# A change to a kernel

A Trainium2 kernel in raw Bass. Each change is traced through the code before it is run; then its result is given, and at the end why.

## The inputs

The reference program's inputs, by name, type and shape:

~~~text
x: float32 [16, 112, 256]
ctx_1024: float32 [16, 375, 256]
L0_attn_Wq: float32 [256, 256]
L0_attn_bq: float32 [256]
L0_attn_Wk: float32 [256, 256]
L0_attn_bk: float32 [256]
L0_attn_Wv: float32 [256, 256]
L0_attn_bv: float32 [256]
L0_attn_Wo: float32 [256, 256]
L0_attn_bo: float32 [256]
L0_attn_relpos_table: float32 [128, 256]
L0_attn_ln_gamma: float32 [256]
L0_attn_ln_beta: float32 [256]
L0_attn_Wrk: float32 [256, 256]
L0_attn_brk: float32 [256]
L0_attn_Wrq: float32 [256, 256]
L0_attn_brq: float32 [256]
L0_xattn_Wq: float32 [256, 256]
L0_xattn_Wk: float32 [256, 256]
L0_xattn_Wv: float32 [256, 256]
L0_xattn_gru_wih: float32 [768, 256]
L0_xattn_gru_whh: float32 [768, 256]
L0_xattn_gru_bih: float32 [768]
L0_xattn_gru_bhh: float32 [768]
L0_xattn_slot_norm_w: float32 [256]
L0_xattn_input_norm_w: float32 [256]
L0_ffn_w_gate: float32 [704, 256]
L0_ffn_w_up: float32 [704, 256]
L0_ffn_w_down: float32 [256, 704]
~~~

## The kernel

This version passes the check below. Parts that the changes do not touch are left out, as marked.

~~~python
from contextlib import ExitStack
import concourse.bass as bass
from concourse import mybir
F32 = mybir.dt.float32
I32 = mybir.dt.int32
ALU = mybir.AluOpType
ACT = mybir.ActivationFunctionType
AX = mybir.AxisListType
P = 128
B, S, D = 16, 112, 256
NH, HD, WIN = 16, 16, 128
M_CTX = 375
I_FF = 704
T = B * S
KT = D // P
HH = NH // 2
BH = B * HH
LN_EPS = 1e-5
NEG = -1.0e30
def decoder_kernel(nc, a, out, debug=None):
    with ExitStack() as ctx:
        ident = ctx.enter_context(nc.sbuf_tensor("ident", [P, P], F32))
        x_tok = ctx.enter_context(nc.sbuf_tensor("x_tok", [S, B, D], F32))
        project_and_attend(nc, a, ident, x_tok)
        if debug == "attn":
            return dump(nc, out, x_tok)
# ... lines 27 to 29 left out
        with ExitStack() as inner:
            w = SlotWeights(nc, inner)
            join_and_fold(nc, a, ident, x_tok, x_T, w)
            if debug == "join":
                return dump(nc, out, x_tok)
            rounds(nc, a, ident, x_T, w, w_gu, w_dn)
        feed_forward(nc, ident, x_tok, x_T, w_gu, w_dn, out)
def after(eng, sem, count):
    if not (isinstance(count, int) and count <= 0):
        eng.wait_ge(sem, count)
def wait_apart(eng, settled, sem, count):
    if isinstance(count, int):
        after(eng, sem, count)
    else:
        count = eng.to_reg(count)
        eng.wait_ge(*settled)
        eng.wait_ge(sem, count)
def steps(eng, n, body, head=1, tail=0):
    for i in range(head):
        body(i)
    with eng.Fori(head, n - tail) as i:
        body(i)
    for i in range(n - tail, n):
        body(i)
def by_pairs(eng, step):
    for b in range(6):
        step(b, b % 2)
    with eng.Fori(3, B // 2 - 2) as n:
        step(2 * n, 0)
        step(2 * n + 1, 1)
    for b in range(B - 4, B):
        step(b, b % 2)
def exists(b):
    return not isinstance(b, int) or 0 <= b < B
# ... lines 64 to 82 left out
def quantise(eng, q, src, done, count, i, before=None):
    if i:
        eng.wait_ge(before or done, count)
    if i == 0:
        ins = eng.tensor_reduce(q.amax[:, :], blocks(src), AX.X, ALU.max, apply_absolute_value=True)
    elif i == 1:
        ins = eng.tensor_scalar(q.scale[:, :], q.amax[:, :], 1.0 / 6.0, 1e-12, ALU.mult, ALU.max)
    elif i == 2:
        ins = eng.reciprocal(q.inv[:, :], q.scale[:, :])
    elif i == 3:
        ins = eng.scalar_tensor_tensor(out=blocks(q.y[:, :]), in0=blocks(src), scalar=SHRINK, in1=over(q.inv, q.parts, q.nb),
                                       op0=ALU.mult, op1=ALU.mult)
    elif i == 4:
        ins = eng.tensor_scalar(q.m[:, :].bitcast(I32), q.y[:, :].bitcast(I32), EXPONENT, None, ALU.bitwise_and)
    elif i == 5:
        ins = eng.tensor_scalar(q.m[:, :], q.m[:, :], 1.0, MAGIC, ALU.max, ALU.mult)
# ... lines 99 to 103 left out
def row(v, parts):
    return v.rearrange("(o n) -> o n", o=1).broadcast_to([parts, v.shape[0]])
def dump(nc, out, t):
    with nc.semaphore("dump_sem") as s, nc.Block() as block:
        @block.sync
        def _(sp):
            sp.dma_start(out.rearrange("b s d -> s b d"), t[:, :, :]).then_inc(s, 16)
            sp.wait_ge(s, 16)
def project_and_attend(nc, a, ident, o_tok):
    with ExitStack() as ctx:
        def sb(name, shape, dt=F32):
            return ctx.enter_context(nc.sbuf_tensor(name, shape, dt))
        def sem(name):
            return ctx.enter_context(nc.semaphore(name))
        q_scr = nc.dram_tensor("q_scratch", [4, P, T], F32, kind="Internal").ap()
        qk_T = sb("qk_T", [P, 4, T])
        v_tok = sb("v_tok", [S, B, NH, HD + 1])
        rel_T = sb("rel_T", [P, 4, 240])
        head_mask = sb("head_mask", [P, HH])
        project(nc, a, ident, qk_T, v_tok, rel_T, head_mask, q_scr)
        attend(nc, ident, qk_T, v_tok, rel_T, head_mask, q_scr, o_tok)
def project(nc, a, ident, qk_T, v_tok, rel_T, head_mask, q_scr):
    PAIR = 2 * S
    NP = B // 2
    with ExitStack() as ctx:
        def sb(name, shape, dt=F32):
            return ctx.enter_context(nc.sbuf_tensor(name, shape, dt))
        def ps(name, shape):
            return ctx.enter_context(nc.psum_tensor(name, shape, F32))
        def sem(name):
            return ctx.enter_context(nc.semaphore(name))
# ... lines 135 to 172 left out
        def _(sp):
            def load(i, slot):
                sp.dma_start(x_in[:, slot], a["x"][bass.ds(2 * i, 2)].rearrange("b s d -> s b d")).then_inc(s_x[slot], 16)
            def store(i):
                sp.wait_ge(s_qke, i + 1)
                sp.dma_start(q_scr[:, :, bass.ds(i * PAIR, PAIR)].rearrange("k p t -> p k t"),
# ... lines 179 to 181 left out
            def two(n):
                for u in range(2):
                    sp.wait_ge(s_tr, 2 * n + u + 1)
                    load(2 * n + u + 2, u)
                    store(2 * n + u)
            steps(sp, NP // 2 - 1, two)
            store(NP - 2)
            store(NP - 1)
            sp.wait_ge(s_scr, 16 * NP)
        @block.gpsimd
        def _(pool):
            pool.memset(ident[:, :], 0.0).then_inc(s_id, 1)
# ... lines 194 to 198 left out
            pool.affine_select(out=ident[:, :], in_=ident[:, :], compare_op=ALU.not_equal, fill=1.0,
# ... lines 200 to 210 left out
        def _(act):
# ... lines 212 to 217 left out
            act.dma_start(v_bias[:, :], row(a["bv"], S)).then_inc(s_w, 16)
            act.dma_start(ln_gb[:, 0], row(a["ln_gamma"], P)).then_inc(s_tab, 16)
            act.dma_start(ln_gb[:, 1], row(a["ln_beta"], P)).then_inc(s_tab, 16)
# ... lines 221 to 225 left out
            act.copy(e_T[:, :, :, :].rearrange("p t k w -> p (t k w)"), tr_ps[:, 0, :]).then_inc(s_rele, 1)
# ... lines 227 to 233 left out
            def pairs(n):
                for u in range(2):
                    i = 2 * n + u
                    act.wait_ge(s_tr, i + 1)
                    after(act, s_mm, i - 1)
                    act.copy(x_T[:, u].rearrange("p k b s -> p (k b s)"), tr_ps[:, u, 0:2 * PAIR]).then_inc(s_te, 1)
            steps(act, NP // 2, pairs)
        @block.tensor
        def _(pe):
            pe.wait_ge(s_id, 2)
            pe.wait_ge(s_rel, 9)
            for t in range(2):
                for k in range(KT):
                    at = (t * KT + k) * P
                    mm = pe.transpose(tr_ps[:, 0, at:at + P], rel_e[:, t, k * P:(k + 1) * P], ident[:, :])
# ... lines 249 to 260 left out
            def turn(i, u, count):
                pe.wait_ge(s_x[u], 16 * count)
                after(pe, s_te, i - 1)
                for b in range(2):
                    for k in range(KT):
                        at = k * PAIR + b * S
                        mm = pe.transpose(tr_ps[:, u, at:at + S], x_in[:, u, b, k * P:(k + 1) * P], ident[0:S, 0:S])
                mm.then_inc(s_tr, 1)
            def multiply(i, u):
                pe.wait_ge(s_te, i + 1)
                after(pe, s_qke, i)
# ... lines 272 to 275 left out
                after(pe, s_ve, i)
# ... lines 277 to 281 left out
            def pairs(n, last=False):
                turn(2 * n + 1, 1, n + 1)
                multiply(2 * n, 0)
                if not last:
# ... lines 286 to 288 left out
            with pe.Fori(1, NP // 2 - 1) as n:
                pairs(n)
            pairs(NP // 2 - 1, last=True)
        @block.vector
        def _(dve):
# ... lines 294 to 302 left out
            for t in range(2):
                dve.tensor_scalar(rel_tab[:, t], rel_tab[:, t], rel_mv[:, t, 0:1], rel_rs[:, t:t + 1],
                                  ALU.subtract, ALU.mult).then_inc(s_rel, 1)
            dve.wait_ge(s_rel, 7)
            dve.tensor_tensor(rel_tab[:, :, :], rel_tab[:, :, :], ln_gb[:, 0:1].broadcast_to([P, 2, D]), ALU.mult).then_inc(s_rel, 1)
# ... lines 308 to 319 left out
            steps(dve, NP, pairs)
def attend(nc, ident, qk_T, v_tok, rel_T, head_mask, q_scr, o_tok):
# ... lines 322 to 324 left out
    with ExitStack() as ctx:
        def sb(name, shape, dt=F32):
            return ctx.enter_context(nc.sbuf_tensor(name, shape, dt))
        def ps(name, shape):
            return ctx.enter_context(nc.psum_tensor(name, shape, F32))
        def sem(name):
            return ctx.enter_context(nc.semaphore(name))
# ... lines 332 to 363 left out
        NT = B
        @block.vector
        def _(dve):
            def spreads(half, base, which):
                src = qk_T[:, 2 * which:2 * which + 2].rearrange("p f (b t) -> p f b t", b=B)[:, half]
                for c in range(NC):
                    g = base + c
                    after(dve, s_rm, g - 3)
                    dve.tensor_tensor(spread[:, c % 4].rearrange("p n (b h) -> p n b h", b=B),
                                      src[:, :, c * NB:(c + 1) * NB].rearrange("p b n -> p n b").unsqueeze(3).broadcast_to([P, NB, B, HH]),
                                      head_mask[:, :].unsqueeze(1).unsqueeze(1).broadcast_to([P, NB, B, HH]),
                                      ALU.mult).then_inc(s_sp, 1)
            def add(t, b, u):
                dve.wait_ge(s_log, t + 1)
                after(dve, s_pt, t - 1)
# ... lines 379 to 385 left out
            def neg_max(t, u):
                dve.wait_ge(s_max, t + 1)
                after(dve, s_exp, t - 1)
                dve.tensor_scalar(neg_top[:, u], top[:, u], -scale, None, ALU.mult).then_inc(s_neg, 1)
            def norm(t, b, half, u):
                dve.wait_ge(s_pv, t + 1)
                after(dve, s_o, t - 1)
                dve.reciprocal(inv[:, u], o_ps[0:S, u, 0:HH * (HD + 1)].rearrange("s (h d) -> s h d", h=HH)[:, :, HD]).then_inc(s_inv, 1)
                dve.wait_ge(s_inv, t + 1)
                dve.tensor_tensor(o_tok[:, b, bass.ds(half * P, P)].rearrange("s (h d) -> s h d", h=HH),
                                  o_ps[0:S, u, 0:HH * (HD + 1)].rearrange("s (h d) -> s h d", h=HH)[:, :, 0:HD],
                                  inv[:, u].unsqueeze(2).broadcast_to([S, HH, HD]), ALU.mult).then_inc(s_o, 1)
            def half_(half):
# ... lines 399 to 409 left out
                def two(n, last=False):
                    t = t0 + 2 * n
                    logits(t + 3, 2 * n + 3, 1)
                    norm(t, 2 * n, half, 0)
                    if not last:
                        logits(t + 4, 2 * n + 4, 0)
                    norm(t + 1, 2 * n + 1, half, 1)
                steps(dve, NT // 2 - 2, two)
                two(NT // 2 - 2, last=True)
                norm(t0 + NT - 2, NT - 2, half, 0)
                norm(t0 + NT - 1, NT - 1, half, 1)
# ... lines 421 to 423 left out
        def _(act):
            def relative(base, dst, half):
                for c in range(NC):
                    g = base + c
                    act.wait_ge(s_rm, g + 1)
                    act.copy(dst[:, c * NB:(c + 1) * NB].rearrange("s n m -> s (n m)"), big[0:S, c % 4, :]).then_inc(s_re, 1)
# ... lines 430 to 434 left out
            def evac(t, u):
                act.wait_ge(s_pt, t + 1)
                after(act, s_pv, t - 1)
                act.copy(prob_T[:, u].rearrange("s (k h) j -> s k (h j)", k=2), pt_ps[0:S, :, 0:4 * S]).then_inc(s_pte, 1)
            for half in range(2):
# ... lines 440 to 447 left out
                def two(n):
                    for u in range(2):
                        evac(t0 + 2 * n + u, u)
                        expo(t0 + 2 * n + 2 + u, u)
                steps(act, NT // 2 - 1, two)
# ... lines 453 to 455 left out
        def _(pool):
            for u in range(2):
                for h in range(HH):
                    pool.tensor_copy(rhs[0:S, u, h], ident[0:S, 0:S]).then_inc(s_one, 1)
            def stage(t, b, u):
                wait_apart(pool, (s_one, 2 * HH), s_log, t - 1)
                pool.tensor_copy(lhs[0:S, u], c2p[:, :, bass.ds(b * HH, HH)].rearrange("s i h -> s h i")).then_inc(s_stage, 1)
            for half in range(2):
# ... lines 464 to 470 left out
                def two(n):
                    for u in range(2):
                        stage(t0 + 2 * n + u, 2 * n + u, u)
                steps(pool, NT // 2, two)
        @block.sync
        def _(sp):
            def rows(t, b, half, u):
                after(sp, s_log, t - 1)
                for dst, f in ((lhs, half), (rhs, 2 + half)):
                    src = q_scr[f].rearrange("(h d) (b t) -> d h b t", d=HD, b=B)[:, :, b]
                    sp.dma_start(dst[S:P, u], src).then_inc(s_rows[u], 16)
            for half in range(2):
                def two(n):
                    for u in range(2):
                        rows(half * NT + 2 * n + u, 2 * n + u, half, u)
                steps(sp, NT // 2, two)
        @block.tensor
        def _(pe):
            def relative(base, which, half):
                for c in range(NC):
                    g = base + c
                    pe.wait_ge(s_sp, g + 1)
                    after(pe, s_re, g - 3)
# ... lines 494 to 499 left out
            def logits(t, u, count):
                pe.wait_ge(s_stage, t + 1)
                pe.wait_ge(s_rows[u], 32 * count)
                after(pe, s_add, t - 1)
# ... lines 504 to 507 left out
            def turn(t, u):
                pe.wait_ge(s_exp, t + 1)
                after(pe, s_pte, t)
                for h in range(HH):
                    mm = pe.transpose(pt_ps[0:S, h // 4, (h % 4) * S:(h % 4 + 1) * S], soft[:, u, h], ident[0:S, 0:S])
                mm.then_inc(s_pt, 1)
            def values(t, b, half, u):
                pe.wait_ge(s_pte, t + 1)
                after(pe, s_o, t - 1)
# ... lines 517 to 520 left out
            for half in range(2):
# ... lines 522 to 533 left out
                def two(n, last=False):
                    turn(t0 + 2 * n + 1, 1)
                    logits(t0 + 2 * n + 3, 1, half0 + n + 2)
                    values(t0 + 2 * n, 2 * n, half, 0)
                    turn(t0 + 2 * n + 2, 0)
                    if not last:
                        logits(t0 + 2 * n + 4, 0, half0 + n + 3)
                    values(t0 + 2 * n + 1, 2 * n + 1, half, 1)
                steps(pe, NT // 2 - 2, two)
                two(NT // 2 - 2, last=True)
                turn(t0 + NT - 1, 1)
                values(t0 + NT - 2, NT - 2, half, 0)
                values(t0 + NT - 1, NT - 1, half, 1)
class SlotWeights:
    def __init__(self, nc, ctx):
        def sb(name, shape):
            return ctx.enter_context(nc.sbuf_tensor(name, shape, F32))
        self.scores = sb("w_scores", [P, KT, D])
        self.gx = sb("w_gx", [P, KT, 3 * D])
        self.gh = sb("w_gh", [P, KT, 3 * D])
        self.b_rz = sb("b_rz", [P, 4])
        self.b_hn = sb("b_hn", [P, KT])
        self.b_in = sb("b_in", [P, KT])
        self.ones = sb("ones_mat", [P, P])
def join_and_fold(nc, a, ident, x_tok, x_T, w):
    NG = 6
    with ExitStack() as ctx:
        def sb(name, shape, dt=F32):
            return ctx.enter_context(nc.sbuf_tensor(name, shape, dt))
        def ps(name, shape):
            return ctx.enter_context(nc.psum_tensor(name, shape, F32))
        def sem(name):
# ... lines 566 to 576 stand in the diff
        in_row = sb("in_row", [P, D])
        bih = sb("bih", [P, NG])
        bhh = sb("bhh", [P, NG])
        neg_half = sb("neg_half", [S, 1])
        x_in = sb("x_again", [S, 2, D])
        o_st = sb("o_staged", [S, 2, D])
        o_T = sb("o_T", [P, 2, KT, S])
        y = sb("y", [S, 2, D])
        y_n = sb("y_normed", [S, 2, D])
        st = sb("y_stats", [S, 2, 6])
        mv = sb("y_mean_var", [S, 2, 2])
        rs = sb("y_rstd", [S, 2, 1])
        f_ps = ps("f_ps", [P, 3, 512])
# ... lines 590 to 598 stand in the diff
        s_x = [sem(f"x_again_in_{i}") for i in range(2)]
        s_st = sem("o_staged_done")
        s_ot = sem("o_transposed")
        s_ote = sem("o_T_ready")
        s_y = sem("wo_multiplied")
        s_xb = sem("x_plus_bo")
        s_ya = sem("y_added")
        s_bn = sem("y_stats_done")
        s_mv = sem("y_mean_var_done")
        s_rs = sem("y_rstd_done")
        s_var = sem("y_var_eps")
        s_yn = sem("y_normed_ready")
        s_cp = sem("x_tok_written")
        s_yt = sem("y_transposed")
        s_yte = sem("x_T_written")
        block = ctx.enter_context(nc.Block())
        @block.sync
# ... lines 616 to 621 stand in the diff
            sp.dma_start(bo[:, :], row(a["bo"], S)).then_inc(s_w, 16)
            with sp.Fori(0, B // 2 - 1) as n:
                for u in range(2):
                    sp.wait_ge(s_ya, 2 * n + u + 1)
                    load(2 * n + u + 2, u)
        @block.gpsimd
        def _(pool):
# ... lines 629 to 708 stand in the diff
                dve.wait_ge(s_ya, b + 1)
                dve.bn_stats(st[:, u], y[:, u]).then_inc(s_bn, 1)
                wait_apart(dve, (s_w, 32), s_bn, b + 1)
# ... lines 712 to 749 stand in the diff
                pe.wait_ge(s_st, b + 1)
                after(pe, s_ote, b)
                for k in range(KT):
                    mm = pe.transpose(ot_ps[:, k * S:(k + 1) * S], o_st[:, u, k * P:(k + 1) * P], ident[0:S, 0:S])
                mm.then_inc(s_ot, 1)
            def project_o(b, u):
                pe.wait_ge(s_ote, b + 1)
                after(pe, s_ya, b - 1)
                for k in range(KT):
                    mm = pe.matmul(y_ps[0:S, u, 0:D], o_T[:, u, k], wo[:, k], start=(k == 0), stop=(k == KT - 1))
                mm.then_inc(s_y, 1)
            def turn_y(b, u):
                pe.wait_ge(s_yn, b + 1)
                after(pe, s_yte, b)
                for k in range(KT):
# ... lines 765 to 783 stand in the diff
    GT = GB * S
    MT, MP = 3, M_CTX // 3
    CH = GB
    R = 3
    RMS_EPS = 1e-6
    with ExitStack() as ctx:
        def sb(name, shape, dt=F32):
            return ctx.enter_context(nc.sbuf_tensor(name, shape, dt))
        def ps(name, shape):
            return ctx.enter_context(nc.psum_tensor(name, shape, F32))
        def sem(name):
            return ctx.enter_context(nc.semaphore(name))
        cn = sb("ctx_rows", [MP, 2, GB * MT, D])
        c_T = sb("ctx_T", [P, 2, KT, GB * MT * MP])
        junk = sb("ctx_squares", [MP, CH, D])
        ssq = sb("ctx_ssq", [MP, 2, CH])
        rstd = sb("ctx_rstd", [MP, 2, CH])
        nhalf = sb("neg_halves", [MP, CH])
        eps = sb("sqrt_eps", [P, 1])
        sq = sb("h_squared", [P, KT, GT])
        rt = sb("h_rms", [P, GT])
        rsb = sb("h_scale", [P, GT])
        q_T = sb("slot_q_T", [P, KT, GT])
        ss = sb("scores", [MP, 2, MT, S])
        mx = sb("score_max", [MP, 2, MT])
        nmx = sb("score_neg_max", [MP, 2, MT])
        ex = sb("score_exp", [MP, 2, MT, S])
        sm = sb("score_sum", [MP, 2, MT])
        rsm = sb("score_rsum", [MP, 2, MT])
        at = sb("slot_attn", [MP, 2, MT, S])
        cs = sb("attn_colsum", [P, 2, S])
        up = sb("slot_update", [P, KT, GB, S])
# ... lines 816 to 866 left out
        def all_rounds(eng, one):
            with eng.Fori(0, G // 2) as gg:
                for c in range(2 * R):
                    one(6 * gg + c, 2 * gg + c // R, c // R, c % R)
# ... lines 871 to 874 left out
        def _(sp):
            def load(g, v):
                sp.dma_start(cn[:, v], ctx_rows[bass.ds(g * GB * M_CTX, GB * M_CTX)].rearrange("(t m) d -> m t d", m=MP)).then_inc(s_ctx[v], 16)
            load(0, 0)
            for i, name in enumerate(("w_gate", "w_up")):
                sp.dma_start(w_gu[:, i * WT:(i + 1) * WT], a[name].rearrange("(t r) d -> r t d", r=WR)).then_inc(s_w, 16)
            sp.dma_start(w_dn[:, :, :], a["w_down"].rearrange("(k p) i -> p k i", p=P)).then_inc(s_w, 16)
            with sp.Fori(0, G // 2) as gg:
                for v in range(2):
                    wait_apart(sp, (s_k, 2), s_h, (2 * gg + v) * R * KT + KT)
# ... lines 885 to 888 left out
        def _(pool):
# ... lines 890 to 892 left out
            def chunk(n, v, k, u):
                wait_apart(pool, (s_k, 2), s_csq, n + 1)
                pool.tensor_scalar(rstd[:, u], ssq[:, u], 1.0 / D, RMS_EPS, ALU.mult, ALU.add).then_inc(s_cvar, 1)
# ... lines 896 to 899 left out
                pool.tensor_tensor(t, t, rstd[:, u].unsqueeze(2).broadcast_to([MP, CH, D]), ALU.mult).then_inc(s_cn, 1)
# ... lines 901 to 904 left out
        def _(act):
            def chunk(n, v, k, u, count):
                act.wait_ge(s_ctx[v], 16 * count)
                after(act, s_crs, n - 1)
# ... lines 909 to 912 left out
            def turned(n, v, k):
                for i in range(2):
                    act.wait_ge(s_ct, 2 * n + i + 1)
                    act.copy(c_T[:, v, :, (k * CH + 2 * i) * MP:(k * CH + 2 * i + 2) * MP],
# ... lines 917 to 922 left out
            def one(rd, g, v, r):
                h = h_of(g)
                wait_apart(act, (s_k, 2), s_h, 2 * rd + KT)
                act.activation(sq[:, :, :], h, ACT.Square).then_inc(s_sq, 1)
                act.wait_ge(s_q, rd + 1)
                act.copy(q_T[:, :, :], gate[:, 1:3, 0:GT]).then_inc(s_qe, 1)
                act.wait_ge(s_ss, rd + 1)
                act.activation(rt[:, :], sc[:, 1, 0:GT], ACT.Sqrt, bias=eps[:, :]).then_inc(s_rt, 1)
                for k in range(KT):
                    act.wait_ge(s_hn, 2 * rd + k + 1)
                    act.activation(hn[:, k], gate[:, 3 if k == 0 else 0, 0:GT], ACT.Identity, scale=0.5,
                                   bias=w.b_hn[:, k:k + 1]).then_inc(s_hne, 1)
                for b in range(GB):
                    act.wait_ge(s_nm, GB * rd + b + 1)
                    for j in range(MT):
                        ins = act.activation(ex[:, b % 2, j], ss[:, b % 2, j], ACT.Exp,
                                             bias=nmx[:, b % 2, j:j + 1], accum_out=sm[:, b % 2, j:j + 1])
                    ins.then_inc(s_ex, 1)
                for k in range(KT):
                    act.wait_ge(s_r, 2 * rd + k + 1)
                    act.activation(tr[:, k], gate[:, 1 + k, 0:GT], ACT.Tanh, scale=0.5, bias=w.b_rz[:, k:k + 1]).then_inc(s_re, 1)
                chunk(rd + 3, 1 - v, r, (3 * v + r + 1) % 2, loads(v))
                for k in range(KT):
                    act.wait_ge(s_xne, 2 * rd + k + 1)
                    act.activation(tn[:, k], tn[:, k], ACT.Tanh, bias=w.b_in[:, k:k + 1]).then_inc(s_n, 1)
                for k in range(KT):
                    act.wait_ge(s_z, 2 * rd + k + 1)
                    act.activation(tz[:, k], sc[:, k, 0:GT], ACT.Tanh, scale=0.5,
                                   bias=w.b_rz[:, 2 + k:3 + k]).then_inc(s_ze, 1)
                turned(rd + 3, 1 - v, r)
            with act.Fori(0, G // 2) as gg:
                def loads(v):
                    return gg + 1 + v
                for c in range(2 * R):
                    one(6 * gg + c, 2 * gg + c // R, c // R, c % R)
        @block.vector
        def _(dve):
            def weight_piece(rd, gg, c):
# ... lines 961 to 968 left out
                dve.tensor_tensor(blocks(piece), blocks(q.y[:, :]), over(q.scale, q.parts, q.nb), ALU.mult).then_inc(s_qw, 1)
            def one(rd, g, v, r, gg):
# ... lines 971 to 973 left out
                def softmax(b):
# ... lines 975 to 977 left out
                    dve.tensor_tensor(ss[:, u], sc[0:MP, u, 0:MT * S].rearrange("m (j s) -> m j s", j=MT),
                                      rsb[0:MP, b * S:(b + 1) * S].unsqueeze(1).broadcast_to([MP, MT, S]), ALU.mult).then_inc(s_ssc, 1)
# ... lines 980 to 982 left out
                    dve.tensor_scalar(nmx[:, u], mx[:, u], -1.0, None, ALU.mult).then_inc(s_nm, 1)
                def attn(b):
# ... lines 985 to 989 left out
                    dve.tensor_tensor(at[:, u], ex[:, u], rsm[:, u].unsqueeze(2).broadcast_to([MP, MT, S]), ALU.mult).then_inc(s_at, 1)
                def update(b):
# ... lines 992 to 998 left out
                    dve.tensor_tensor(up[:, :, b], u_ps[:, u, 0:KT * S].rearrange("p (k s) -> p k s", k=KT),
                                      cs[:, u].unsqueeze(1).broadcast_to([P, KT, S]), ALU.mult).then_inc(s_upe, 1)
# ... lines 1001 to 1014 left out
                for k in range(KT):
                    dve.wait_ge(s_re, 2 * rd + k + 1)
                    dve.wait_ge(s_hne, 2 * rd + k + 1)
                    dve.scalar_tensor_tensor(out=tr[:, k], in0=tr[:, k], scalar=1.0, in1=hn[:, k], op0=ALU.add, op1=ALU.mult).then_inc(s_rh, 1)
# ... lines 1019 to 1025 left out
                for k in range(KT):
                    dve.wait_ge(s_d, 2 * rd + k + 1)
                    dve.wait_ge(s_ze, 2 * rd + k + 1)
                    dve.scalar_tensor_tensor(out=dh[:, k], in0=tz[:, k], scalar=1.0, in1=dh[:, k], op0=ALU.add, op1=ALU.mult).then_inc(s_zd, 1)
                    dve.wait_ge(s_zd, 2 * rd + k + 1)
                    dve.scalar_tensor_tensor(out=h[:, k], in0=dh[:, k], scalar=0.5, in1=tn[:, k], op0=ALU.mult, op1=ALU.add).then_inc(s_h, 1)
            with dve.Fori(0, G // 2) as gg:
                for c in range(2 * R):
                    one(6 * gg + c, 2 * gg + c // R, c // R, c % R, gg)
        @block.tensor
        def _(pe):
            def turn(n, v, k):
                pe.wait_ge(s_cn, n + 1)
                for i in range(2):
                    for kt in range(KT):
                        for t in range(2):
                            mm = pe.transpose(u_ps[:, i, (kt * 2 + t) * MP:(kt * 2 + t + 1) * MP],
                                              cn[:, v, k * CH + 2 * i + t, kt * P:(kt + 1) * P], ident[0:MP, 0:MP])
                    mm.then_inc(s_ct, 1)
            for k in range(R):
                after(pe, s_cte, 2 * k)
# ... lines 1047 to 1052 left out
            def one(rd, g, v, r):
# ... lines 1054 to 1057 left out
                for k in range(KT):
                    pe.wait_ge(s_h, 2 * rd + k + 1)
                    for bank, weights, tile in ((1, w.scores, 0), (2, w.scores, 1), (3, w.gh, 4)):
# ... lines 1061 to 1069 left out
                def scores(b):
# ... lines 1071 to 1090 left out
                scores(0)
                pe.wait_ge(s_rt, rd + 1)
                scores(1)
                gates(gate[:, 1], w.gh, 0, h, True, False)
                update(0)
                scores(2)
                update(1)
                scores(3)
# ... lines 1099 to 1105 left out
                gates(gate[:, 1], w.gx, 0, u, False, True).then_inc(s_r, 1)
                gates(gate[:, 2], w.gx, 1, u, False, True).then_inc(s_r, 1)
                pe.wait_ge(s_hne, 2 * (rd + 1))
                gates(gate[:, 3], w.gx, 4, u, True, True).then_inc(s_xn, 1)
                gates(gate[:, 0], w.gx, 5, u, True, True).then_inc(s_xn, 1)
                for k in range(KT):
                    gates(sc[:, k], w.gx, 2 + k, u, False, True).then_inc(s_z, 1)
                turn(rd + 3, 1 - v, r)
            all_rounds(pe, one)
def feed_forward(nc, ident, x_tok, x_T, w_gu, w_dn, out):
# ... lines 1116 to 1120 left out
    with ExitStack() as ctx:
        def sb(name, shape, dt=F32):
            return ctx.enter_context(nc.sbuf_tensor(name, shape, dt))
        def ps(name, shape):
            return ctx.enter_context(nc.psum_tensor(name, shape, F32))
        def sem(name):
            return ctx.enter_context(nc.semaphore(name))
# ... lines 1128 to 1147 left out
        o_st = sb("out_staged", [S, 2, D])
# ... lines 1149 to 1153 left out
        s_c = sem("ffn_constants")
        s_wt = sem("weights_transposed")
        s_we = sem("weights_T_ready")
        s_st = sem("slots_staged")
# ... lines 1158 to 1183 left out
        def _(sp):
            def two(n):
                for u in range(2):
                    b = 2 * n + u
                    sp.wait_ge(s_o, b + 1)
                    sp.dma_start(out[b], o_st[:, u]).then_inc(s_out[u], 16)
            with sp.Fori(0, B // 2) as n:
                two(n)
            for u in range(2):
                sp.wait_ge(s_out[u], 16 * (B // 2))
        @block.gpsimd
        def _(pool):
            pool.memset(nhalf[:, :], -0.5).then_inc(s_c, 1)
            pool.wait_ge(s_c, 1)
# ... lines 1198 to 1203 left out
            def scale_x(b, u):
# ... lines 1205 to 1207 left out
                after(pool, s_tx, b - 1)
                pool.tensor_tensor(blocks(xq[:, u]), blocks(qx[u].y[:, :]), over(qx[u].scale, S, qx[u].nb), ALU.mult).then_inc(s_xq, 1)
            def scale_h(b, u):
                quantise(pool, qh[u], None, s_ph, H_STEPS * (b + 1), H_STEPS, before=s_qh)
                pool.wait_ge(s_ph, b + 1)
                after(pool, s_th, b - 1)
                pool.tensor_tensor(blocks(hq[:, u]), blocks(qh[u].y[:, :]), over(qh[u].scale, S, qh[u].nb), ALU.mult).then_inc(s_hq, 1)
# ... lines 1215 to 1227 left out
            pow3(B - 2, 0)
            pow3(B - 1, 1)
        @block.scalar
        def _(act):
            def stage(b, u):
                wait_apart(act, (s_c, 1), s_ts, b - 1)
                act.copy(st[:, u], x_T[:, :, bass.ds(b * S, S)]).then_inc(s_st, 1)
            def xq_out(b, u):
                act.wait_ge(s_tx, b + 1)
                after(act, s_gu, b - 1)
                act.copy(xq_T[:, u].rearrange("p k s -> p (k s)"), xq_ps[:, 0:KT * S]).then_inc(s_xe, 1)
            def silu(b, u):
                act.wait_ge(s_gu, b + 1)
                after(act, s_hh, b - 1)
                act.activation(sg[:, u, 0:512], gu_ps[0:S, 0, :], ACT.Silu)
                act.activation(sg[:, u, 512:I_FF], gu_ps[0:S, 1, 0:I_FF - 512], ACT.Silu).then_inc(s_sg, 1)
            def hq_out(b, u):
                act.wait_ge(s_th, b + 1)
                after(act, s_dn, b - 1)
                act.copy(hq_T[:, u, 0:4].rearrange("p t s -> p (t s)"), hq_ps[:, 0, 0:4 * S])
                act.copy(hq_T[:, u, 4], hq_ps[:, 1, 0:S])
                act.copy(hq_T[0:LAST, u, 5], hq_ps[0:LAST, 1, S:2 * S]).then_inc(s_he, 1)
            stage(0, 0)
            stage(1, 1)
            for i in range(2):
                for k in range(KT):
                    for half in range(2):
                        n = (i * KT + k) * 2 + half
                        act.wait_ge(s_wt, n + 1)
                        act.copy(wgu_T[:, k, i * I_FF + half * 4 * WR:i * I_FF + (half + 1) * 4 * WR],
                                 hq_ps[:, half, 0:4 * WR]).then_inc(s_we, 1)
            for t in range(IT):
                h = P if t < IT - 1 else LAST
                act.wait_ge(s_wt, 8 + t + 1)
                act.copy(wdn_T[0:h, t], hq_ps[0:h, t % 2, 0:D]).then_inc(s_we, 1)
            xq_out(0, 0)
            stage(2, 0)
            def step(b, u):
# ... lines 1266 to 1268 left out
                if exists(b + 3):
                    stage(b + 3, 1 - u)
# ... lines 1271 to 1273 left out
            hq_out(B - 2, 0)
            hq_out(B - 1, 1)
        @block.vector
        def _(dve):
            def start(i, b, u, s_in, y, sums, s_y, stat, mv, rs, s_v):
                if i == 0:
                    dve.wait_ge(s_in, b + 1)
                    dve.tensor_tensor(y[:, u], sums[0:S, 0:D], x_tok[:, b], ALU.add).then_inc(s_y, 1)
                elif i == 1:
                    dve.wait_ge(s_y, 3 * b + 1)
                    dve.bn_stats(stat[:, u], y[:, u]).then_inc(s_y, 1)
                elif i == 2:
                    wait_apart(dve, (s_ts, 1), s_y, 3 * b + 2)
                    dve.bn_aggr(mv[:, u], stat[:, u]).then_inc(s_y, 1)
                else:
                    dve.wait_ge(s_y, 3 * b + 3)
                    dve.tensor_scalar(rs[:, u], mv[:, u, 1:2], LN_EPS, None, ALU.add).then_inc(s_v, 1)
# ... lines 1291 to 1294 left out
            def end2(b, u):
                dve.wait_ge(s_p2, b + 1)
                dve.tensor_scalar(x_tok[:, b], y2[:, u], mv2[:, u, 0:1], rs2[:, u], ALU.subtract, ALU.mult).then_inc(s_x2, 1)
                wait_apart(dve, (s_ts, 1), s_x2, b + 1)
                after(dve, s_xq, b - 1)
            def quant_x(i, b, u):
                quantise(dve, qx[u], x_tok[:, b], s_qx, X_STEPS * b + i, i)
            def hidden(b, u):
                dve.wait_ge(s_sg, b + 1)
                dve.tensor_tensor(hh[:, u, 0:1024 - I_FF], sg[:, u, 0:1024 - I_FF], gu_ps[0:S, 1, I_FF - 512:512], ALU.mult)
                dve.tensor_tensor(hh[:, u, 1024 - I_FF:I_FF], sg[:, u, 1024 - I_FF:I_FF], gu_ps[0:S, 2, 0:N2 - 1024], ALU.mult).then_inc(s_hh, 1)
            def quant_h(i, b, u):
                if i == 0:
                    dve.wait_ge(s_hh, b + 1)
                    after(dve, s_hq, b - 1)
                quantise(dve, qh[u], hh[:, u], s_qh, H_STEPS * b + i, i)
            def end3(b, u):
                dve.wait_ge(s_p3, b + 1)
                if isinstance(b, int):
                    after(dve, s_out[u], 16 * (b // 2))
                else:
                    dve.wait_ge(s_out[u], (b - u) * 8)
                dve.tensor_scalar(o_st[:, u], y3[:, u], mv3[:, u, 0:1], rs3[:, u], ALU.subtract, ALU.mult).then_inc(s_o, 1)
# ... lines 1318 to 1342 left out
            end3(B - 3, 1)
            for b in (B - 2, B - 1):
# ... lines 1345 to 1348 left out
        def _(pe):
            def turn_s(b, u):
                pe.wait_ge(s_st, b + 1)
                if isinstance(b, int) and b < 2:
                    after(pe, s_y2, b)
                else:
                    pe.wait_ge(s_xe, b - 1)
                for k in range(KT):
                    mm = pe.transpose(s_ps[0:S, k * P:(k + 1) * P], st[:, u, k], ident[:, :])
                mm.then_inc(s_ts, 1)
            def turn_x(b, u):
                pe.wait_ge(s_xq, b + 1)
                pe.wait_ge(s_y2, 3 * min(b + 1, B - 1) + 1 if isinstance(b, int) else 3 * b + 4)
                for k in range(KT):
                    mm = pe.transpose(xq_ps[:, k * S:(k + 1) * S], xq[:, u, k * P:(k + 1) * P], ident[0:S, 0:S])
                mm.then_inc(s_tx, 1)
            def gate_up(b, u):
                pe.wait_ge(s_xe, b + 1)
                after(pe, s_hh, b)
# ... lines 1368 to 1371 left out
            def turn_h(b, u):
                pe.wait_ge(s_hq, b + 1)
                after(pe, s_he, b)
                for t in range(IT):
                    h = P if t < IT - 1 else LAST
                    mm = pe.transpose(hq_ps[0:h, t // 4, (t % 4) * S:(t % 4 + 1) * S], hq[:, u, t * P:t * P + h], ident[0:S, 0:S])
                mm.then_inc(s_th, 1)
            def down(b, u):
                pe.wait_ge(s_he, b + 1)
                after(pe, s_y3, 3 * (b - 2) + 1 if exists(b - 2) else 0)
# ... lines 1382 to 1386 left out
            for i in range(2):
                for k in range(KT):
                    for half in range(2):
                        n = (i * KT + k) * 2 + half
                        after(pe, s_we, n - 1)
# ... lines 1392 to 1445 left out
~~~

## The check

Each version is built for the chip and then run in the instruction-level simulator with its race detector on. The run must end, and the outputs must be finite and agree with the reference within bounds. A version can fail by a data race, a semaphore race, a deadlock, NaN or inf, wrong values, a read of memory that it has not written, or a refusal by the build. The simulator fills memory that was never written with NaN and refuses most reads of bytes that still belong to an earlier tile.

## Change 1, to the kernel above

~~~diff
--- before.py
+++ after.py
@@ -566,11 +566,11 @@
             return ctx.enter_context(nc.semaphore(name))
         wo = sb("wo", [P, KT, D])
         bo = sb("bo_row", [S, D])
+        wih = sb("wih", [P, NG, D])
+        whh = sb("whh", [P, NG, D])
         wq = sb("slot_wq", [P, KT, D])
         wk = sb("slot_wk", [P, KT, D])
         wv = sb("slot_wv", [P, KT, D])
-        wih = sb("wih", [P, NG, D])
-        whh = sb("whh", [P, NG, D])
         wih_T = sb("wih_T", [P, KT, 3 * D])
         slot_w = sb("slot_w", [P, KT])
         in_w = sb("in_w", [P, KT])
@@ -590,9 +590,13 @@
         ot_ps = ps("ot_ps", [P, 512])
         y_ps = ps("y_ps", [P, 2, 512])
         yt_ps = ps("yt_ps", [P, 512])
+        banks = (f_ps[:, 0:2], y_ps)
         s_w = sem("join_weights_in")
+        s_tw = sem("gate_and_score_weights_in")
         s_fw = sem("fold_weights_in")
+        s_rw = sem("row_weights_in")
         s_f = sem("fold_multiplied")
+        s_fs = sem("scores_folded")
         s_fe = sem("fold_evacuated")
         s_fb = sem("fold_biases")
         s_c = sem("join_constants")
@@ -616,6 +620,10 @@
         def _(sp):
             def load(b, u):
                 sp.dma_start(x_in[:, u], a["x"][b]).then_inc(s_x[u], 16)
+            sp.dma_start(wih[:, :, :], a["xgru_wih"].rearrange("(k p) n -> p k n", p=P)).then_inc(s_tw, 16)
+            sp.dma_start(wq[:, :, :], a["xWq"].rearrange("(k p) n -> p k n", p=P)).then_inc(s_tw, 16)
+            for t, v in ((slot_w[:, :], a["xslot_norm_w"]), (in_row[:, :], row(a["in_row"], P))):
+                sp.dma_start(t, v).then_inc(s_rw, 16)
             load(0, 0)
             load(1, 1)
             sp.dma_start(wo[:, :, :], a["Wo"].rearrange("(k p) n -> p k n", p=P)).then_inc(s_w, 16)
@@ -629,80 +637,84 @@
             pool.memset(neg_half[:, :], -0.5).then_inc(s_c, 1)
             pool.memset(w.ones[:, :], 1.0).then_inc(s_c, 1)
             pool.wait_ge(s_c, 1)
-            def stage(b, u):
-                wait_apart(pool, (s_c, 2), s_ot, b - 1)
-                pool.tensor_copy(o_st[:, u], x_tok[:, b]).then_inc(s_st, 1)
-            def finish(b, u):
+            def power(b, u):
                 pool.wait_ge(s_var, b + 1)
                 pool.tensor_tensor(rs[:, u], rs[:, u], neg_half[:, :], ALU.pow).then_inc(s_rs, 1)
+            def write(b, u):
                 wait_apart(pool, (s_c, 2), s_yn, b + 1)
                 pool.tensor_copy(x_tok[:, b], y_n[:, u]).then_inc(s_cp, 1)
-            stage(0, 0)
+            power(0, 0)
             def two(n, last=False):
-                stage(2 * n + 1, 1)
-                finish(2 * n, 0)
+                power(2 * n + 1, 1)
+                write(2 * n, 0)
                 if not last:
-                    stage(2 * n + 2, 0)
-                finish(2 * n + 1, 1)
-            two(0)
-            with pool.Fori(1, B // 2 - 1) as n:
-                two(n)
+                    power(2 * n + 2, 0)
+                write(2 * n + 1, 1)
+            steps(pool, B // 2 - 1, two)
             two(B // 2 - 1, last=True)
         @block.scalar
         def _(act):
-            act.dma_start(wih[:, :, :], a["xgru_wih"].rearrange("(k p) n -> p k n", p=P)).then_inc(s_fw, 16)
-            act.dma_start(whh[:, :, :], a["xgru_whh"].rearrange("(k p) n -> p k n", p=P)).then_inc(s_fw, 16)
-            for t, v in ((wq, "xWq"), (wk, "xWk"), (wv, "xWv")):
-                act.dma_start(t[:, :, :], a[v].rearrange("(k p) n -> p k n", p=P)).then_inc(s_fw, 16)
-            act.dma_start(slot_w[:, :], a["xslot_norm_w"]).then_inc(s_fw, 16)
+            act.dma_start(whh[:, :, :], a["xgru_whh"].rearrange("(k p) n -> p k n", p=P)).then_inc(s_tw, 16)
+            act.dma_start(wk[:, :, :], a["xWk"].rearrange("(k p) n -> p k n", p=P)).then_inc(s_tw, 16)
+            act.dma_start(wv[:, :, :], a["xWv"].rearrange("(k p) n -> p k n", p=P)).then_inc(s_fw, 16)
             act.dma_start(in_w[:, :], a["xinput_norm_w"]).then_inc(s_fw, 16)
-            act.dma_start(in_row[:, :], row(a["in_row"], P)).then_inc(s_fw, 16)
             act.dma_start(bih[:, :], a["xgru_bih"]).then_inc(s_fw, 16)
             act.dma_start(bhh[:, :], a["xgru_bhh"]).then_inc(s_fw, 16)
             for k in range(KT):
                 for i, dst in enumerate((wih_T, w.gh)):
                     act.wait_ge(s_f, 2 * k + i + 1)
-                    act.copy(dst[:, k].rearrange("p (n m) -> p n m", n=2), f_ps[:, 0:2, 0:3 * P]).then_inc(s_fe, 1)
-            act.wait_ge(s_fw, 10 * 16)
+                    act.copy(dst[:, k].rearrange("p (n m) -> p n m", n=2), banks[i][:, :, 0:3 * P]).then_inc(s_fe, 1)
+            act.wait_ge(s_fw, 4 * 16)
             for k in range(KT):
                 act.wait_ge(s_f, 5 + k)
-                act.activation(w.gx[:, k].rearrange("p (n m) -> p n m", n=2), f_ps[:, 0:2, 0:3 * P], ACT.Copy,
+                act.activation(w.gx[:, k].rearrange("p (n m) -> p n m", n=2), banks[k][:, :, 0:3 * P], ACT.Copy,
                                scale=in_w[:, k:k + 1]).then_inc(s_fe, 1)
+            def stage(b, u):
+                wait_apart(act, (s_fw, 4 * 16), s_ot, b - 1)
+                act.copy(o_st[:, u], x_tok[:, b]).then_inc(s_st, 1)
             def one(b, u):
                 act.wait_ge(s_ot, b + 1)
                 after(act, s_y, b - 1)
                 act.copy(o_T[:, u].rearrange("p k s -> p (k s)"), ot_ps[:, 0:KT * S]).then_inc(s_ote, 1)
             def back(b):
-                wait_apart(act, (s_fw, 10 * 16), s_yt, b + 1)
+                wait_apart(act, (s_fw, 4 * 16), s_yt, b + 1)
                 act.copy(x_T[:, :, bass.ds(b * S, S)], yt_ps[:, 0:KT * S].rearrange("p (k s) -> p k s", k=KT)).then_inc(s_yte, 1)
+            stage(0, 0)
+            stage(1, 1)
             one(0, 0)
             def two(n, last=False):
+                if not last:
+                    stage(2 * n + 2, 0)
                 one(2 * n + 1, 1)
+                if not isinstance(n, int) or n:
+                    back(2 * n - 1)
+                if not last:
+                    stage(2 * n + 3, 1)
+                    one(2 * n + 2, 0)
                 back(2 * n)
-                if not last:
-                    one(2 * n + 2, 0)
-                back(2 * n + 1)
             two(0)
             with act.Fori(1, B // 2 - 1) as n:
                 two(n)
             two(B // 2 - 1, last=True)
+            back(B - 1)
         @block.vector
         def _(dve):
-            dve.wait_ge(s_fw, 10 * 16)
+            dve.wait_ge(s_fw, 4 * 16)
             dve.tensor_tensor(w.b_rz[:, :], bih[:, 0:4], bhh[:, 0:4], ALU.add).then_inc(s_fb, 1)
             dve.tensor_scalar(w.b_hn[:, :], bhh[:, 4:6], 0.5, None, ALU.mult).then_inc(s_fb, 1)
             dve.tensor_copy(w.b_in[:, :], bih[:, 4:6]).then_inc(s_fb, 1)
             dve.wait_ge(s_fb, 1)
             dve.tensor_scalar(w.b_rz[:, :], w.b_rz[:, :], 0.5, None, ALU.mult).then_inc(s_fb, 1)
+            dve.wait_ge(s_rw, 32)
+            dve.wait_ge(s_fs, 1)
             for k in range(KT):
-                dve.wait_ge(s_f, 7 + k)
-                dve.scalar_tensor_tensor(out=w.scores[:, k], in0=f_ps[:, 2, 0:D], scalar=slot_w[:, k:k + 1],
-                                         in1=in_row[:, :], op0=ALU.mult, op1=ALU.mult).then_inc(s_fe, 1)
+                dve.scalar_tensor_tensor(out=w.scores[:, k], in0=f_ps[:, 2, k * D:(k + 1) * D], scalar=slot_w[:, k:k + 1],
+                                         in1=in_row[:, :], op0=ALU.mult, op1=ALU.mult).then_inc(s_fb, 1)
             dve.wait_ge(s_w, 32)
             def xb(b, u, count):
                 dve.wait_ge(s_x[u], 16 * count)
                 dve.tensor_tensor(x_in[:, u], x_in[:, u], bo[:, :], ALU.add).then_inc(s_xb, 1)
-            def norm(b, u):
+            def start(b, u):
                 dve.wait_ge(s_xb, b + 1)
                 dve.wait_ge(s_y, b + 1)
                 dve.tensor_tensor(y[:, u], y_ps[0:S, u, 0:D], x_in[:, u], ALU.add).then_inc(s_ya, 1)
@@ -712,38 +724,47 @@
                 dve.bn_aggr(mv[:, u], st[:, u]).then_inc(s_mv, 1)
                 dve.wait_ge(s_mv, b + 1)
                 dve.tensor_scalar(rs[:, u], mv[:, u, 1:2], LN_EPS, None, ALU.add).then_inc(s_var, 1)
+            def finish(b, u):
                 dve.wait_ge(s_rs, b + 1)
                 after(dve, s_yt, b - 1)
                 after(dve, s_cp, b - 1)
                 dve.tensor_scalar(y_n[:, u], y[:, u], mv[:, u, 0:1], rs[:, u], ALU.subtract, ALU.mult).then_inc(s_yn, 1)
-            def two(n):
-                xb(2 * n, 0, n + 1)
-                norm(2 * n, 0)
-                xb(2 * n + 1, 1, n + 1)
-                norm(2 * n + 1, 1)
-            steps(dve, B // 2, two)
+            xb(0, 0, 1)
+            xb(1, 1, 1)
+            start(0, 0)
+            def two(n, last=False):
+                start(2 * n + 1, 1)
+                finish(2 * n, 0)
+                if not last:
+                    xb(2 * n + 2, 0, n + 2)
+                    start(2 * n + 2, 0)
+                finish(2 * n + 1, 1)
+                if not last:
+                    xb(2 * n + 3, 1, n + 2)
+            steps(dve, B // 2 - 1, two)
+            two(B // 2 - 1, last=True)
         @block.tensor
         def _(pe):
-            pe.wait_ge(s_fw, 10 * 16)
+            pe.wait_ge(s_tw, 4 * 16)
             for k in range(KT):
                 for i, src in enumerate((wih, whh)):
-                    after(pe, s_fe, 2 * k + i)
+                    after(pe, s_fe, 2 * k + i - 1)
                     for j in range(NG):
-                        mm = pe.transpose(f_ps[:, j // 3, (j % 3) * P:(j % 3 + 1) * P], src[:, j, k * P:(k + 1) * P], ident[:, :])
+                        mm = pe.transpose(banks[i][:, j // 3, (j % 3) * P:(j % 3 + 1) * P], src[:, j, k * P:(k + 1) * P], ident[:, :])
                     mm.then_inc(s_f, 1)
-            pe.wait_ge(s_fe, 4)
+                if k == 0:
+                    for kq in range(KT):
+                        for e in range(KT):
+                            mm = pe.matmul(f_ps[:, 2, kq * D:(kq + 1) * D], wq[:, e, kq * P:(kq + 1) * P], wk[:, e, :],
+                                           start=(e == 0), stop=(e == KT - 1))
+                    mm.then_inc(s_fs, 1)
+            pe.wait_ge(s_fw, 4 * 16)
             for k in range(KT):
-                pe.wait_ge(s_fe, 4 + k)
+                pe.wait_ge(s_fe, 3 + k)
                 for n in range(2):
                     for e in range(KT):
-                        mm = pe.matmul(f_ps[:, n, 0:3 * P], wv[:, e, k * P:(k + 1) * P], wih_T[:, e, n * 3 * P:(n + 1) * 3 * P],
+                        mm = pe.matmul(banks[k][:, n, 0:3 * P], wv[:, e, k * P:(k + 1) * P], wih_T[:, e, n * 3 * P:(n + 1) * 3 * P],
                                        start=(e == 0), stop=(e == KT - 1))
-                mm.then_inc(s_f, 1)
-            for k in range(KT):
-                if k:
-                    pe.wait_ge(s_fe, 7)
-                for e in range(KT):
-                    mm = pe.matmul(f_ps[:, 2, 0:D], wq[:, e, k * P:(k + 1) * P], wk[:, e, :], start=(e == 0), stop=(e == KT - 1))
                 mm.then_inc(s_f, 1)
             pe.wait_ge(s_w, 32)
             def turn_o(b, u):
@@ -765,19 +786,23 @@
                     mm = pe.transpose(yt_ps[:, k * S:(k + 1) * S], y_n[:, u, k * P:(k + 1) * P], ident[0:S, 0:S])
                 mm.then_inc(s_yt, 1)
             turn_o(0, 0)
+            pe.wait_ge(s_fe, 6)
             project_o(0, 0)
             def two(n, last=False):
                 turn_o(2 * n + 1, 1)
+                if not isinstance(n, int) or n:
+                    turn_y(2 * n - 1, 1)
                 project_o(2 * n + 1, 1)
+                if not last:
+                    turn_o(2 * n + 2, 0)
                 turn_y(2 * n, 0)
                 if not last:
-                    turn_o(2 * n + 2, 0)
                     project_o(2 * n + 2, 0)
-                turn_y(2 * n + 1, 1)
             two(0)
             with pe.Fori(1, B // 2 - 1) as n:
                 two(n)
             two(B // 2 - 1, last=True)
+            turn_y(B - 1, 1)
 def rounds(nc, a, ident, x_T, w, w_gu, w_dn):
     GB = 4
     G = B // GB
~~~

### Trace

1. Hunks in order.
- 566: `wih`, `whh` are allocated earlier, same shapes.
- 590: `banks = (f_ps[:, 0:2], y_ps)`; new semaphores `s_tw`, `s_rw`, `s_fs`.
- 616: SP loads `wih`, `wq` (`s_tw`) and `slot_w`, `in_row` (`s_rw`).
- 629, Pool: `stage` leaves; `finish` splits into `power` and `write`.
- 629, ACT: `whh`, `wk` on `s_tw`, four DMAs on `s_fw`; evacuations read `banks`; `stage` arrives; the loop is reordered.
- 629, DVE: scores wait on `s_rw`, `s_fs` and increment `s_fb`.
- 712, DVE: `norm` splits into `start` and `finish`.
- 712, PE: the fold alternates banks; scores go to `f_ps[:, 2]`; `s_fe` counts drop by one.
- 765, PE: `s_fe >= 6` before `project_o(0, 0)`; the loop is reordered.

2. DMA counts. `s_tw` gets four DMAs, and PE waits for 64. `s_fw` gets `wv`, `in_w`, `bih`, `bhh`, and PE, ACT and DVE wait for 64. `s_rw` gets two, with a wait for 32. `s_w` keeps `wo`, `bo` at 32. Every wait is the full total, the only safe value by the Trainium skill, "DMA: Bandwidth & Descriptors".

3. Fold transposes, `after(pe, s_fe, 2 * k + i - 1)`. Only ACT increments `s_fe` now: copies 1 to 4, then the `w.gx` activations 5 and 6.
- (k0,i0): count -1, writes `f_ps[:, 0:2]`, `s_f`=1.
- (k0,i1): count 0, writes `y_ps`, `s_f`=2.
- (k1,i0): `s_fe >= 1`, copy 1 has emptied `f_ps`, `s_f`=3.
- (k1,i1): `s_fe >= 2`, copy 2 has emptied `y_ps`, `s_f`=4.
ACT waits for `s_f` 1 to 4 and reads the matching `banks[i]`. Copy 1 writes `wih_T[:, 0]`, 2 `w.gh[:, 0]`, 3 `wih_T[:, 1]`, 4 `w.gh[:, 1]`. `y_ps` is `[P, 2, 512]`, the same shape as `f_ps[:, 0:2]`.

4. `wv` matmuls, `pe.wait_ge(s_fe, 3 + k)`. Is 3 enough at k=0? The matmuls read `wih_T[:, 0]` and `wih_T[:, 1]` (copies 1 and 3) and overwrite `f_ps[:, 0:2]`, last read by copy 3. ACT's queue is strict FIFO per the Trainium skill, "PSUM — Partial Sum Buffer", so count 3 is copies 1 to 3. At k=1, count 4 frees `y_ps`. `s_f` reaches 5 and 6, which `act.wait_ge(s_f, 5 + k)` expects. `project_o(0, 0)` next writes `y_ps`, behind `pe.wait_ge(s_fe, 6)`, the activation that read `banks[1]`.

5. Scores. kq=0 fills columns 0:256 of bank 2 and kq=1 fills 256:512, exactly 512. Does the second `start=True` spoil the first group? It clears the bank's bits and not its data, and group 0 has had both of its matmuls by then. Matmuls complete in program order, so `s_fs` on the last covers all four. DVE reads bank 2 after `s_fs >= 1` and `s_rw >= 32`; no engine touches that bank afterwards. The instruction has one PSUM input. The only wait on `s_fb` is `>= 1`, passed before the new increments are issued.

6. ACT `stage` reads `x_tok[:, b]` and writes `o_st[:, u]`. It waits `s_ot >= b - 1`, the end of `turn_o(b-2)`, which read that slot. For b=0,1 `after` skips. Pool's `write(b)` overwrites `x_tok[:, b]` after `s_yn >= b+1`. That follows from `s_st`, `s_ot`, `s_ote`, `s_y`, `s_ya` and on to `s_yn`, so the staged read is complete. `wait_apart` settles on `s_fw >= 64`, already met.

7. Slots with DVE running one `start` ahead. The DVE order is xb0, xb1, start0, then start1, finish0, xb2, start2, finish1, xb3.
- `x_in`: `load(b+2)` waits `s_ya >= b+1`. `xb(2n+2, 0, n+2)` waits 16(n+2): b=2 is the second load of slot 0, 32; b=15 (n=6) is the eighth of slot 1, 128. `start` waits `s_xb >= b+1`, and the xb calls increment in order of b.
- `rs[:, u]`: `start(b)` writes, `power(b)` waits `s_var`, `finish(b)` waits `s_rs`.
- Can `start(b+2)` overwrite `y[:, u]`, `mv`, `rs` while `finish(b)` reads them? At n=0: finish0, xb2, start2. The passing code had three or more waited instructions in between; now there is one, `xb2`, with `s_xb >= 3`. For slot 1 the order is finish1, xb3, start3 with `s_xb >= 4`. In both cases the wait is on an instruction issued after the finish on the strict-FIFO DVE queue, so finish precedes the write. `mv` and `rs` are written later still, behind `s_bn` and `s_mv`.
- `y_n[:, u]`: `finish(b)` keeps `s_yt >= b-1` and `s_cp >= b-1`, the two readers of b-2.

8. PSUM in the loop. `ot_ps`: `turn_o(b)` waits `s_ote >= b`, `one(b)` waits `s_ot >= b+1`. `yt_ps`: `turn_y(b)` waits `s_yte >= b`, `back(b)` waits `s_yt >= b+1`. `y_ps[u]`: `project_o(b)` waits `s_ya >= b-1`. `o_T[u]`: `one(b)` waits `s_y >= b-1`. Per-function order stays ascending: `back` runs 0, then 1, 2, then 3, 4, up to 13, 14, 15, and `turn_y` likewise; `stage` reaches 15 at n=6.

9. Deadlock trace. o=turn_o, p=project_o, y=turn_y.
PE: o0 p0 | o1 p1 o2 y0 p2 | o3 y1 p3 o4 y2 p4.
ACT: st0 st1 one0 | st2 one1 st3 one2 back0 | st4 one3 back1 st5 one4 back2.
Pool: pow0 | pow1 wr0 pow2 wr1 | pow3 wr2.
- o0, one0, p0, start0, pow0 run. o1 needs st1 and one0. st2 needs `s_ot` 1, one1 needs `s_ot` 2. p1 follows, then start1, then finish0 (`s_rs` 1).
- st3 needs `s_ot` 2. o2 needs st2 and one1. one2 needs `s_ot` 3 and `s_y` 1. y0 needs finish0. back0 follows y0. p2 needs one2 and `s_ya` 1.
- Pool: pow1 after start1, wr0 after finish0, pow2 after start2 (p2, xb2, and load2 after `s_ya` 1). finish1 needs `s_rs` 2 only.
- n=1: st4 needs `s_ot` 3. o3 needs st3, one2. one3 needs `s_y` 2. y1 needs finish1 and back0. p3 lets start3 run. finish2 needs `s_rs` 3, `s_yt` 1, `s_cp` 1, all met. wr1 precedes pow3 and needs finish1, met. finish3 needs y1 and wr1.
- Last trip: PE o15 y13 p15 y14 y15; ACT one15 back13 back14 back15; DVE start15 finish14 finish15; Pool pow15 wr14 wr15. y14 needs back13 and finish14 (`s_yt` 13, `s_cp` 13: wr12 in trip 6). finish15 needs y13 and wr13, both earlier. No cycle.

10. Build. `steps(pool, 7, two)` and `steps(dve, 7, two)` give head 0 and `Fori(1, 7)`. `not isinstance(n, int) or n` short-circuits for a register. ACT's `x_tok[:, b]` with a register `b` is an SBUF copy with a dynamic offset in a later dim. The register demand in ACT's loop grows, and the Trainium skill does not say what the limit is. No memory is added.

11. Weighing. No wait count disagrees with its producer, and no cycle appears. The riskiest new access is the k=0 `wv` matmul overwriting `f_ps[:, 0:2]` while reading `wih_T[:, 1]`, closed by `pe.wait_ge(s_fe, 3 + k)`. The next is the `y[:, u]` rewrite after `finish`, closed by `dve.wait_ge(s_xb, b + 1)`. The remaining risk is the builder's handling of the larger ACT loop. A pass is expected.

Verdict before the run: it passes the check (chance of passing: 77 in 100).

### Result

The version passed the check.

## Why change 1 passed

A near version deadlocked:

~~~text
DeadlockException: Deadlock detected!
simulate(): machine quiescent with 12 timeline(s) still parked — deadlock:
  The program has branches, so an instruction said to be still to come may never run.
  Core 0: ACT is stuck at I-3346 (EventSemaphore, just before kernel.py:681): fold_weights_in (Sem139) is 64 and must be >= 160. Everything found on this core that adds to it has run; ACT I-3293 (DMACopy, kernel.py:662) is the last in program order.
[cut]
~~~

From that version to this one:

~~~diff
--- before.py
+++ after.py
@@ -678,5 +678,5 @@
                 act.copy(o_T[:, u].rearrange("p k s -> p (k s)"), ot_ps[:, 0:KT * S]).then_inc(s_ote, 1)
             def back(b):
-                wait_apart(act, (s_fw, 10 * 16), s_yt, b + 1)
+                wait_apart(act, (s_fw, 4 * 16), s_yt, b + 1)
                 act.copy(x_T[:, :, bass.ds(b * S, S)], yt_ps[:, 0:KT * S].rearrange("p (k s) -> p k s", k=KT)).then_inc(s_yte, 1)
             stage(0, 0)
~~~

The change splits ten weight DMAs that all incremented `s_fw` over three semaphores, so every old constant `10 * 16` had to follow. `s_fw` now gets four DMAs (`wv`, `in_w`, `bih`, `bhh`), 4 × 16 = 64, and nothing else adds to it. The rule comes from the code: a wait on `s_fw` can be met only at 64 or below.

The easiest wait to miss sits in `back`: `wait_apart(act, (s_fw, 4 * 16), s_yt, b + 1)`. `wait_apart` uses its `settled` pair only when the count is a register; for an integer it calls `after` alone. So `two(0)` never tests the constant, and it first matters inside `act.Fori(1, B // 2 - 1)`.

The near version kept `10 * 16` there. Its message matches: ACT is stuck, `fold_weights_in` "is 64 and must be >= 160", and everything that adds to it has run. The passing kernel had the same line, protected by ten DMAs giving 160. A chip would likely hang as well (not run).

The new bank reuse is held by `after(pe, s_fe, 2 * k + i - 1)`, `pe.wait_ge(s_fe, 3 + k)` and `pe.wait_ge(s_fe, 6)`; no run shows these lines removed, and the pass speaks for the simulator only.

The trace in hindsight. Step 2 decided it: four DMAs on `s_fw`, 64, the value the message prints. Step 6 tested the `settled` pair for `stage`; no step named the one in `back`, where the near version stuck.

Step 11 holds for the check where it says: "closed by `dve.wait_ge(s_xb, b + 1)`". That wait orders the `y[:, u]` rewrite through a later instruction's completion on DVE's in-order queue; the pass accepts this in the simulator, and the chip is not run.

The recounted values in steps 3, 4, 7, 8 and 9 hold. Step 10's doubt about registers in ACT's loop is settled: the build accepted it.

To carry over. When DMAs are moved from one semaphore to others, recount the increments left and search every wait on that semaphore for the old total, including pairs passed to helpers such as `wait_apart` that wait on them only inside a dynamic loop.
